# A change to a kernel

A Trainium2 kernel in raw Bass. Each change is traced through the code before it is run; then its result is given, and at the end why.

## The inputs

From the reference program:

~~~python
kernel_name = 'mk_flamingo_gated_d1_seqx_r8_3654a6'
~~~

The reference program's inputs, by name, type and shape:

~~~text
x: float32 [8, 128, 256]
ctx_2048: float32 [8, 128, 256]
g_xattn: float32 [1]
g_ffn: float32 [1]
L0_xattn_w: float32 [256]
L0_xattn_u: float32 [256]
L0_ffn_SU_ug: float32 [256]
L0_ffn_SU_dp: float32 [1024]
L0_ffn_Wscale_ug: float32 [2048]
L0_ffn_Wscale_dp: float32 [256]
L0_ffn_W_up: float32 [1024, 256]
L0_ffn_W_gate: float32 [1024, 256]
L0_ffn_W_down: float32 [256, 1024]
~~~

## The kernel

This version passes the check below. Parts that the changes do not touch are left out, as marked.

~~~python
from contextlib import ExitStack
import concourse.bass as bass
from concourse import mybir
F32 = mybir.dt.float32
F32R = mybir.dt.float32r
ALU = mybir.AluOpType
ACT = mybir.ActivationFunctionType
P = 128
NB = 8
C = 256
INTER = 1024
CT = C // P
JT = INTER // P
GB = 2
NG = NB // GB
GT = GB * P
PAD = P + 1
SLOTS = NG * JT
EPS = 1e-5
C_MAX, C_MIN = 56.0, -50.0
M_NEG, M_POS = 0.45, 0.05
SCALE_UG = C ** -0.5
SCALE_DP = INTER ** -0.5
V_W, V_U, V_SUG, V_SDP, V_SUP, V_SGATE, V_SOUT = 0, 2, 4, 6, 14, 22, 30
NV = 32
# ... lines 26 to 51 stand in the diff
            return stack.enter_context(nc.sbuf_tensor(name, shape, dt))
        def bank(name):
            return stack.enter_context(nc.psum_tensor(name, [P, 512], F32))
        def sem(name):
            return stack.enter_context(nc.semaphore(name))
        X = sb("X", [P, NB, C])
        V = sb("V", [P, NB, C])
        VR = sb("VR", [NV, P])
        VT = sb("VT", [P, NV])
        GATE = sb("GATE", [P, 2])
        TG = sb("TG", [P, 2])
        HI = sb("HI", [P, 2 * P])
        HP = sb("HP", [P, P], F32R)
        HN = sb("HN", [P, P], F32R)
        NI = sb("NI", [P, P], F32R)
        STEP = sb("STEP", [P, CT, GT])
        STEPR = sb("STEPR", [P, CT, GT], F32R)
# ... lines 69 to 74 stand in the diff
        MPOS = sb("MPOS", [P, CT])
        NEGM = sb("NEGM", [P, CT])
# ... lines 77 to 84 stand in the diff
        DN = sb("DN", [P, CT, JT, P])
        DB = sb("DB", [P, CT, JT, P])
        DTH = sb("DTH", [P, JT, C], F32R)
        DTL = sb("DTL", [P, JT, C], F32R)
        MH = sb("MH", [P, JT, C], F32R)
        ML = sb("ML", [P, JT, C], F32R)
        BS1, BS2 = (sb(n, [P, GB, 6]) for n in ("BS1", "BS2"))
        MV1, MV2 = (sb(n, [P, GB, 2]) for n in ("MV1", "MV2"))
        VE1, VE2, RS1, RS2 = (sb(n, [P, GB]) for n in ("VE1", "VE2", "RS1", "RS2"))
        XHAT = sb("XHAT", [P, GB, C])
        Z = sb("Z", [P, GB, C])
        EA = sb("EA", [P, NG, CT, GB, PAD])
        EV = sb("EV", [P, NG, CT, GB, PAD])
        SQ = sb("SQ", [P, CT, GB, PAD])
        SP_ = sb("SP_", [P, CT, GB, PAD])
        NUM, DEN, LND, R0, ERR, Y0, Y = (sb(n, [P, CT, GB, P]) for n in ("NUM", "DEN", "LND", "R0", "ERR", "Y0", "Y"))
        ZH = sb("ZH", [P, CT, GT], F32R)
        ZL = sb("ZL", [P, CT, GT], F32R)
        FH = sb("FH", [P, 2, CT, GT], F32R)
        FL = sb("FL", [P, 2, CT, GT], F32R)
        S = sb("S", [P, RING, GT])
        H = sb("H", [P, RING, GT])
        HH = sb("HH", [P, JT, GT], F32R)
        HL = sb("HL", [P, JT, GT], F32R)
        UG = [bank(f"UG{i}") for i in range(NBANKS)]
        OD = bank("OD")
        KZ = bank("KZ")
        VX = bank("VX")
        YB = bank("YB")
        IDENT = HI[:, P:2 * P]
        x_in = [sem(f"x{i}_in") for i in range(3)]
        ctx_in = [sem(f"ctx{i}_in") for i in range(3)]
# ... lines 117 to 129 stand in the diff
            "scanned", "mixed", "ln_ready", "r0_ready", "err_ready", "y0_ready", "y_ready", "y_turned"))
        x1_ready, stats2, mv2, ve2, rstd2, z_ready, z_turned, z_hi, z_lo, f_full, f_hi, f_lo = (sem(n) for n in (
            "x1_ready", "stats2", "mv2", "ve2", "rstd2", "z_ready", "z_turned", "z_hi", "z_lo", "f_full", "f_hi", "f_lo"))
        silu_ready, h_ready, h_hi, h_lo, down_full, out_ready = (sem(n) for n in (
            "silu_ready", "h_ready", "h_hi", "h_lo", "down_full", "out_ready"))
        x_v = x.rearrange("b p c -> p b c")
        ctx_v = ctx.rearrange("b p c -> p b c")
# ... lines 137 to 175 stand in the diff
        @block.sync
        def _(sp):
            def load_x(i):
                b = slice(GB * i, GB * (i + 1) if i < 2 else NB)
                sp.dma_start(X[:, b, :], x_v[:, b, :]).then_inc(x_in[i], 16)
            def load_ctx(i):
                b = slice(GB * i, GB * (i + 1) if i < 2 else NB)
                sp.dma_start(V[:, b, :], ctx_v[:, b, :]).then_inc(ctx_in[i], 16)
            load_x(0)
            sp.dma_start(VR[:, :], vecs).then_inc(vec_in, 16)
            sp.dma_start(HI[:, :], consts).then_inc(const_in, 16)
            sp.wait_ge(step_clear, 1)
            for r in (0, 32):
                sp.dma_start(STEP[r:r + CT, :, :].rearrange("p t n -> p (t n)"), steps).then_inc(step_in, 16)
            load_ctx(0)
            sp.dma_start(GATE[:, :], gates).then_inc(gate_in, 16)
            for h in range(2):
# ... lines 193 to 195 left out
                for m, w in enumerate((w_gate, w_up)):
                    j = slice(h * JT // 2, (h + 1) * JT // 2)
                    sp.dma_start(WN[:, m, j, :], w.rearrange("(t p) c -> p t c", p=P)[:, j, :]).then_inc(w_in[m, h], 16)
            for t in range(CT):
                sp.dma_start(DN[:, t, :, :], w_down.rearrange("(t p) (j q) -> p t j q", p=P, q=P)[:, t, :, :]).then_inc(wd_in[t], 16)
            load_x(2)
            load_ctx(2)
            for g in range(NG):
                sp.wait_ge(out_ready, g + 1)
                sp.dma_start(out_v[:, GB * g:GB * (g + 1), :], X[:, GB * g:GB * (g + 1), :]).then_inc(stored, 16)
            sp.wait_ge(stored, 16 * NG)
        @block.gpsimd
# ... lines 208 to 254 stand in the diff
                i.then_inc(a_ready, 1)
            def reciprocal(g):
                act.wait_ge(mixed, 2 * g + 1)
                act.activation(LND[:, :, :, :], DEN[:, :, :, :], ACT.Ln).then_inc(ln_ready, 1)
# ... lines 259 to 339 stand in the diff
                    i = dve.tensor_scalar(dst[:, b, :], X[:, GB * g + b, :], MV[:, b, 0:1], RS[:, b:b + 1], ALU.subtract, ALU.mult)
                i.then_inc(ready, 1)
            def stage(name, g):
                if name == "stats1":
# ... lines 344 to 382 stand in the diff
                                             scalar=2.0, in1=Y0[:, :, :, :].rearrange("p t b q -> p (t b q)"), op0=ALU.subtract,
                                             op1=ALU.mult).then_inc(y_ready, 1)
                elif name == "residual":
                    dve.wait_ge(y_turned, g + 1)
                    xg = X[:, GB * g:GB * (g + 1), :]
# ... lines 388 to 398 stand in the diff
                    i.then_inc(z_lo, 1)
                elif name == "fwht":
                    dve.wait_ge(f_hi, g + 1)
# ... lines 402 to 469 stand in the diff
                    dve.wait_ge(alpha, 2)
                if q >= RING:
# ... lines 472 to 490 stand in the diff
                            pe.matmul(KZ[:, t * GT + b * P:t * GT + (b + 1) * P], XHAT[:, b, t * P:(t + 1) * P], IDENT, is_transpose=True,
                                      start=(t == 0 and b == 0), stop=False, skip_group_check=True)
                    if g == 0:
                        pe.wait_ge(wplus, 3)
                        pe.wait_ge(steps_r, 1)
# ... lines 496 to 506 stand in the diff
                    i.then_inc(v_turned, 1)
                elif name == "y":
                    pe.wait_ge(y_ready, g + 1)
                    for b in range(GB):
                        for t in range(CT):
# ... lines 512 to 531 stand in the diff
            def prep(item):
# ... lines 533 to 538 stand in the diff
                    return
# ... lines 540 to 545 stand in the diff
                        src = WN[:, m, j0 + i, t * P:(t + 1) * P] if kind == "w" else DB[:, t, 2 * n + i, :]
                        a = pe.transpose(fill(item)[:, o:o + P], src, IDENT) if item not in LO_ON_ACT else pe.matmul(
                            fill(item)[:, o:o + P], src, IDENT, is_transpose=True, start=(o == 0), stop=False, skip_group_check=True)
# ... lines 549 to 581 stand in the diff
                    for t in range(CT):
                        for w, f in ((WTH, FH), (WTH, FL), (WTL, FH)):
                            a = pe.matmul(fill(("up", q))[:, m * GT:(m + 1) * GT], w[:, m, j, t, :], f[:, g % 2, t, :], start=(n == 0), stop=(n == 5))
                            n += 1
                a.then_inc(bank_full, 1)
            def down(q):
                g, j = divmod(q, JT)
# ... lines 589 to 611 stand in the diff
                down(q)
def hadamard(n):
    import numpy as np
# ... lines 615 to 618 left out
def kernel(**inputs):
# ... lines 620 to 622 left out
    flat = ("L0_xattn_w", "L0_xattn_u", "L0_ffn_SU_ug", "L0_ffn_SU_dp", "L0_ffn_Wscale_ug", "L0_ffn_Wscale_dp")
    arrays = {
        "x": np.ascontiguousarray(inputs["x"]),
        "ctx": np.ascontiguousarray(inputs["ctx_2048"]),
        "vecs": np.concatenate([np.asarray(inputs[n]) for n in flat]).reshape(NV, P),
        "gates": np.ascontiguousarray(np.broadcast_to(np.concatenate([np.asarray(inputs["g_xattn"]), np.asarray(inputs["g_ffn"])]), (P, 2))),
        "consts": np.ascontiguousarray(np.concatenate([hadamard(P), np.eye(P, dtype=np.float32)], axis=1)),
        "steps": np.kron(np.eye(CT, dtype=np.float32), np.tile(np.arange(P, dtype=np.float32), GB)),
# ... lines 631 to 640 left out
~~~

## The check

Each version is built for the chip and then run in the instruction-level simulator with its race detector on. The run must end, and the outputs must be finite and agree with the reference within bounds. A version can fail by a data race, a semaphore race, a deadlock, NaN or inf, wrong values, a read of memory that it has not written, or a refusal by the build. The simulator fills memory that was never written with NaN and refuses most reads of bytes that still belong to an earlier tile.

## Change 1, to the kernel above

~~~diff
--- before.py
+++ after.py
@@ -26,26 +26,48 @@
 NBANKS = 4
 LAG = 5
 RING = 4
-W_FILLS = [("w", n) for n in range(2 * JT // 2)]
-SLOT_FILLS = {1: [("d", 0), ("d", 1)], 2: [("d", 2), ("d", 3)], 3: [("m", 0), ("m", 1)], 4: [("m", 2), ("m", 3)]}
-ORDER = list(W_FILLS)
-for q in range(SLOTS):
-    ORDER += [("up", q)] + SLOT_FILLS.get(q, [])
+PE_STAGES = {
+    -1: [("keys", 0), ("values", 0), ("w", 0), ("w", 1), ("w_rest", 1), ("w", 2), ("w", 3), ("w_rest", 3), ("y", 0), ("keys", 1), ("w", 4), ("w", 5),
+         ("w_rest", 5), ("turn", 0), ("fwht", 0), ("w", 6), ("w", 7), ("w_rest", 7)],
+    0: [("values", 1)],
+    2: [("d", 0), ("d", 1)], 3: [("keys", 2), ("values", 2), ("d", 2), ("d", 3)], 4: [("y", 1), ("m", 0), ("m", 1)], 5: [("m", 2), ("m", 3)],
+    6: [("turn", 1)], 7: [("fwht", 1)],
+    10: [("keys", 3), ("values", 3)], 11: [("y", 2)], 14: [("turn", 2)], 15: [("fwht", 2)],
+    18: [("y", 3)], 20: [("turn", 3)], 22: [("fwht", 3)]}
+ACT_STAGES = {
+    -1: [("setup", 0), ("keys", 0), ("log_table", 0), ("w_hi", 0), ("recip", 0), ("w_hi", 1), ("w_lo", 1), ("w_hi", 2), ("w_hi", 3), ("w_lo", 3),
+         ("keys", 1), ("silu_table", 0), ("w_hi", 4), ("w_hi", 5), ("w_lo", 5), ("turn", 0), ("fwht", 0), ("w_hi", 6), ("w_hi", 7), ("w_lo", 7)],
+    1: [("scale", 1)],
+    2: [("d_hi", 0), ("d_hi", 1)], 3: [("exp_block", (1, 2)), ("d_hi", 2), ("d_hi", 3)], 4: [("m_hi", 0), ("m_hi", 1)], 5: [("m_hi", 2), ("m_hi", 3)],
+    6: [("turn", 1)], 7: [("fwht", 1)],
+    10: [("exp_block", (2, 3))], 14: [("turn", 2)], 15: [("fwht", 2)],
+    17: [("exp_block", (3, None))], 20: [("turn", 3)], 22: [("fwht", 3)]}
+DVE_STAGES = {
+    -1: [("stats1", 0), ("norm1", 0), ("setup", 0), ("scan_a", 0), ("mix_den", 0), ("av", 0), ("scan_av", 0), ("mix_num", 0), ("quotient", 0),
+         ("w_lo", 0), ("residual", 0), ("norm2", 0), ("stats1", 1), ("norm1", 1), ("w_lo", 2), ("turn", 0), ("w_lo", 4), ("fwht", 0), ("w_lo", 6)],
+    0: [("av", 1)], 1: [("fly", 0), ("fly", 1)], 2: [("fly", 2), ("scan_a", 1), ("mix_den", 1), ("d_lo", 0), ("d_lo", 1)],
+    3: [("scan_av", 1), ("mix_num", 1), ("stats1", 2), ("norm1", 2), ("d_lo", 2), ("d_lo", 3)], 4: [("quotient", 1), ("m_lo", 0), ("m_lo", 1)],
+    5: [("residual", 1), ("m_lo", 2), ("m_lo", 3), ("norm2", 1)], 6: [("turn", 1)], 7: [("av", 2), ("fwht", 1)],
+    8: [("scan_a", 2), ("mix_den", 2)], 9: [("stats1", 3), ("norm1", 3)], 10: [("scan_av", 2), ("mix_num", 2)], 11: [("quotient", 2)],
+    12: [("residual", 2)], 13: [("norm2", 2)], 14: [("av", 3), ("turn", 2)], 15: [("fwht", 2), ("scan_a", 3), ("mix_den", 3)],
+    16: [("scan_av", 3), ("mix_num", 3)], 18: [("quotient", 3)], 19: [("residual", 3), ("norm2", 3)], 20: [("turn", 3)], 22: [("fwht", 3)]}
+POOL_STAGES = {
+    -1: [("rstd1", 0), ("setup", 0), ("error", 0), ("rstd2", 0), ("scale", 0), ("fly", 0), ("rstd1", 1), ("fly", 1), ("fly", 2)],
+    2: [("rstd1", 2)], 3: [("error", 1)], 4: [("rstd2", 1)], 9: [("rstd1", 3)], 10: [("error", 2)], 11: [("rstd2", 2)],
+    17: [("error", 3)], 18: [("rstd2", 3)]}
+def stages(table):
+    return [item for q in range(-1, SLOTS) for item in table.get(q, [])]
+ORDER = []
+for q in range(-1, SLOTS):
+    if q >= 0:
+        ORDER.append(("up", q))
+    ORDER += [item for item in PE_STAGES.get(q, []) if item[0] in ("w", "d", "m")]
 INDEX = {item: n for n, item in enumerate(ORDER)}
-LO_ON_ACT = {("w", n) for n in (1, 3, 5, 7)}
-PE_SLOTS = {1: [("keys", 2)], 4: [("y", 1)], 6: [("turn", 1)], 7: [("fwht", 1)],
-            9: [("keys", 3)], 11: [("y", 2)], 13: [("turn", 2)], 14: [("fwht", 2)],
-            17: [("y", 3)], 19: [("turn", 3)], 20: [("fwht", 3)]}
-ACT_SLOTS = {2: [("exp_block", (1, 2))], 6: [("turn", 1)], 7: [("fwht", 1)],
-             9: [("exp_block", (2, 3))], 13: [("turn", 2)], 14: [("fwht", 2)],
-             15: [("exp_block", (3, None))], 19: [("turn", 3)], 20: [("fwht", 3)]}
-DVE_SLOTS = {0: [("stats1", 2), ("scan", 1)], 1: [("norm1", 2)], 2: [("av", 2)], 3: [("quotient", 1)], 4: [("residual", 1)],
-             5: [("norm2", 1)], 6: [("turn", 1)], 7: [("fwht", 1), ("stats1", 3)],
-             8: [("scan", 2), ("norm1", 3)], 9: [("av", 3)], 10: [("quotient", 2)], 11: [("residual", 2)],
-             12: [("norm2", 2)], 13: [("turn", 2), ("scan", 3)], 14: [("fwht", 2)],
-             16: [("quotient", 3)], 17: [("residual", 3)], 18: [("norm2", 3)], 19: [("turn", 3)], 20: [("fwht", 3)]}
-POOL_SLOTS = {0: [("rstd1", 2)], 3: [("quotient", 1)], 4: [("rstd2", 1)], 7: [("rstd1", 3)],
-              10: [("quotient", 2)], 11: [("rstd2", 2)], 16: [("quotient", 3)], 17: [("rstd2", 3)]}
+KZ_FILLS = [item for item in stages(PE_STAGES) if item[0] in ("keys", "turn")]
+VX_FILLS = [item for item in stages(PE_STAGES) if item[0] in ("values", "fwht")]
+HI_ON_ACT = [(name[0], n) for name, n in stages(ACT_STAGES) if name.endswith("_hi")]
+LO_ON_ACT = [(name[0], n) for name, n in stages(ACT_STAGES) if name.endswith("_lo")]
+LO_ON_DVE = [(name[0], n) for name, n in stages(DVE_STAGES) if name.endswith("_lo")]
 def build(nc, x, ctx, vecs, gates, consts, steps, w_up, w_gate, w_down, out):
     with ExitStack() as stack:
         def sb(name, shape, dt=F32):
@@ -69,6 +91,7 @@
         NEGW = sb("NEGW", [CT, P])
         WPLUS = sb("WPLUS", [P, P], F32R)
         DEC = sb("DEC", [P, CT])
+        NHALF = sb("NHALF", [P, GB])
         SUMU = sb("SUMU", [P, CT])
         CUR = sb("CUR", [P, CT])
         RATIO = sb("RATIO", [P, CT])
@@ -77,8 +100,6 @@
         D = sb("D", [P, CT, GB, PAD])
         ALPHA = sb("ALPHA", [P, JT])
         OUTS = sb("OUTS", [P, CT])
-        NHALF = sb("NHALF", [P, GB])
-        EPST = sb("EPST", [P, GB])
         WN = sb("WN", [P, 2, JT, C])
         WTH = sb("WTH", [P, 2, JT, CT, P], F32R)
         WTL = sb("WTL", [P, 2, JT, CT, P], F32R)
@@ -117,13 +138,14 @@
         const_in, vec_in, step_in, gate_in, stored = (sem(n) for n in ("const_in", "vec_in", "step_in", "gate_in", "stored"))
         w_in = {(m, h): sem(f"w{m}{h}_in") for m in range(2) for h in range(2)}
         wd_in = [sem(f"wd{t}_in") for t in range(CT)]
-        step_clear, plus_clear, pads, halves, d_clear = (sem(n) for n in ("step_clear", "plus_clear", "pads", "halves", "d_clear"))
+        step_clear, plus_clear, pads, d_clear, half = (sem(n) for n in ("step_clear", "plus_clear", "pads", "d_clear", "half"))
         vecs_turned, vecs_kept, tanh_gate, decay_ready, c_ready, m_ready, ratio_ready, decay_set = (sem(n) for n in (
             "vecs_turned", "vecs_kept", "tanh_gate", "decay_ready", "c_ready", "m_ready", "ratio_ready", "decay_set"))
         consts_r, wplus, steps_r, alpha, outs = (sem(n) for n in ("consts_r", "wplus", "steps_r", "alpha", "outs"))
         bank_full, rest_full = sem("bank_full"), sem("rest_full")
         bank_hi, lo_on_act, bank_read = sem("bank_hi"), sem("lo_on_act"), sem("bank_read")
-        wd_scaled, fly_pool, fly_dve = sem("wd_scaled"), sem("fly_pool"), sem("fly_dve")
+        wd_scaled = [sem(f"wd{t}_scaled") for t in range(CT)]
+        fly_pool, fly_dve = sem("fly_pool"), sem("fly_dve")
         stats1, mv1, ve1, rstd1, xhat, k_turned, v_turned, a_ready, av_ready = (sem(n) for n in (
             "stats1", "mv1", "ve1", "rstd1", "xhat", "k_turned", "v_turned", "a_ready", "av_ready"))
         scanned, mixed, ln_ready, r0_ready, err_ready, y0_ready, y_ready, y_turned = (sem(n) for n in (
@@ -137,39 +159,36 @@
         out_v = out.rearrange("b p c -> p b c")
         def fill(item):
             return UG[INDEX[item] % NBANKS]
-        def n_act_lo(upto):
-            return sum(i in LO_ON_ACT for i in ORDER[:upto])
-        def n_dve_read(upto):
-            return sum(i[0] != "up" and i not in LO_ON_ACT for i in ORDER[:upto])
+        def wait_lo(eng, item):
+            if item in LO_ON_ACT:
+                eng.wait_ge(lo_on_act, LO_ON_ACT.index(item) + 1)
+            else:
+                eng.wait_ge(bank_read, LO_ON_DVE.index(item) + 1)
         def wait_bank_free(eng, item):
-            n = INDEX[item] - NBANKS + 1
-            if n > 0:
-                last = ORDER[n - 1]
-                if last in LO_ON_ACT:
-                    eng.wait_ge(lo_on_act, n_act_lo(n))
-                elif last[0] == "up":
+            n = INDEX[item] - NBANKS
+            if n >= 0:
+                last = ORDER[n]
+                if last[0] == "up":
                     eng.wait_ge(h_ready, last[1] + 1)
                 else:
-                    eng.wait_ge(bank_read, n_dve_read(n))
+                    wait_lo(eng, last)
         def n_hi(item):
-            return sum(i[0] != "up" for i in ORDER[:INDEX[item] + 1])
+            return HI_ON_ACT.index(item) + 1
         def parts(item):
             kind, n = item
             if kind == "w":
                 m, j = n % 2, 2 * (n // 2)
                 return [t[:, m, j:j + 2, :, :].rearrange("p j t q -> p (j t q)") for t in (WTH, WTL)]
             return [t[:, 2 * n:2 * n + 2, :].rearrange("p j c -> p (j c)") for t in ((DTH, DTL) if kind == "d" else (MH, ML))]
-        def butterflies(eng, t, done):
-            def stage(step):
-                src, dst = (DN, DB) if step % 2 == 0 else (DB, DN)
-                s, d = (a[:, t, :, :].rearrange("p (n two h) q -> p n two (h q)", two=2, h=1 << step) for a in (src, dst))
-                if step == 0:
-                    eng.wait_ge(wd_scaled, t + 1)
-                else:
-                    eng.wait_ge(done, 2 * step)
-                eng.tensor_tensor(d[:, :, 0, :], s[:, :, 0, :], s[:, :, 1, :], ALU.add).then_inc(done, 1)
-                eng.tensor_tensor(d[:, :, 1, :], s[:, :, 0, :], s[:, :, 1, :], ALU.subtract).then_inc(done, 1)
-            return stage
+        def fly(eng, t, done, step):
+            src, dst = (DN, DB) if step % 2 == 0 else (DB, DN)
+            s, d = (a[:, t, :, :].rearrange("p (n two h) q -> p n two (h q)", two=2, h=1 << step) for a in (src, dst))
+            if step == 0:
+                eng.wait_ge(wd_scaled[t], 1)
+            else:
+                eng.wait_ge(done, 2 * step)
+            eng.tensor_tensor(d[:, :, 0, :], s[:, :, 0, :], s[:, :, 1, :], ALU.add).then_inc(done, 1)
+            eng.tensor_tensor(d[:, :, 1, :], s[:, :, 0, :], s[:, :, 1, :], ALU.subtract).then_inc(done, 1)
         def arrival(g):
             return min(g, 2)
         block = stack.enter_context(nc.Block())
@@ -208,47 +227,48 @@
         def _(pool):
             pool.memset(STEP[:, :, :], 0.0).then_inc(step_clear, 1)
             pool.memset(WPLUS[:, :].bitcast(F32), 0.0).then_inc(plus_clear, 1)
-            pool.memset(NHALF[:, :], -0.5).then_inc(halves, 1)
-            pool.memset(EPST[:, :], EPS).then_inc(halves, 1)
+            pool.memset(NHALF[:, :], -0.5).then_inc(half, 1)
             pool.memset(D[:, :, :, :], 0.0).then_inc(d_clear, 1)
             pool.memset(EA[:, :, :, :, 0:1], 0.0).then_inc(pads, 1)
             pool.memset(EV[:, :, :, :, 0:1], 0.0).then_inc(pads, 1)
             def stage(name, g):
-                if name in ("rstd1", "rstd2"):
-                    mv, MV, ve, VE, rs, RS = (mv1, MV1, ve1, VE1, rstd1, RS1) if name == "rstd1" else (mv2, MV2, ve2, VE2, rstd2, RS2)
-                    pool.wait_ge(mv, g + 1)
-                    pool.tensor_tensor(VE[:, :], MV[:, :, 1], EPST[:, :], ALU.add).then_inc(ve, 1)
+                if name == "setup":
+                    pool.wait_ge(d_clear, 1)
+                    pool.wait_ge(decay_ready, 2)
+                    for t in range(CT):
+                        pool.tensor_scalar(D[:, t, :, 1:PAD], D[:, t, :, 1:PAD], 1.0, DEC[:, t:t + 1], ALU.mult, ALU.add).then_inc(decay_set, 1)
+                    pool.wait_ge(tanh_gate, 2)
+                    pool.tensor_scalar(OUTS[:, :], VT[:, V_SOUT:V_SOUT + CT], TG[:, 1:2], 1.0, ALU.mult, ALU.mult).then_inc(outs, 1)
+                    pool.tensor_scalar(ALPHA[:, :], VT[:, V_SUP:V_SUP + JT], SCALE_DP, 1.0, ALU.mult, ALU.mult).then_inc(alpha, 1)
+                    pool.wait_ge(alpha, 1)
+                    pool.tensor_tensor(ALPHA[:, :], ALPHA[:, :], VT[:, V_SDP:V_SDP + JT], ALU.mult).then_inc(alpha, 1)
+                elif name in ("rstd1", "rstd2"):
+                    ve, VE, rstd, RS = (ve1, VE1, rstd1, RS1) if name == "rstd1" else (ve2, VE2, rstd2, RS2)
+                    pool.wait_ge(half, 1)
                     pool.wait_ge(ve, g + 1)
-                    pool.tensor_tensor(RS[:, :], VE[:, :], NHALF[:, :], ALU.pow).then_inc(rs, 1)
-                else:
+                    pool.tensor_tensor(RS[:, :], VE[:, :], NHALF[:, :], ALU.pow).then_inc(rstd, 1)
+                elif name == "error":
                     pool.wait_ge(r0_ready, g + 1)
-                    pool.tensor_tensor(Y0[:, :, :, :], NUM[:, :, :, :], R0[:, :, :, :], ALU.mult).then_inc(y0_ready, 1)
-            pool.wait_ge(halves, 2)
-            stage("rstd1", 0)
-            pool.wait_ge(d_clear, 1)
-            pool.wait_ge(decay_ready, 2)
-            for t in range(CT):
-                pool.tensor_scalar(D[:, t, :, 1:PAD], D[:, t, :, 1:PAD], 1.0, DEC[:, t:t + 1], ALU.mult, ALU.add).then_inc(decay_set, 1)
-            pool.wait_ge(tanh_gate, 2)
-            pool.tensor_scalar(OUTS[:, :], VT[:, V_SOUT:V_SOUT + CT], TG[:, 1:2], 1.0, ALU.mult, ALU.mult).then_inc(outs, 1)
-            pool.tensor_scalar(ALPHA[:, :], VT[:, V_SUP:V_SUP + JT], SCALE_DP, 1.0, ALU.mult, ALU.mult).then_inc(alpha, 1)
-            pool.wait_ge(alpha, 1)
-            pool.tensor_tensor(ALPHA[:, :], ALPHA[:, :], VT[:, V_SDP:V_SDP + JT], ALU.mult).then_inc(alpha, 1)
-            stage("rstd1", 1)
-            fly = butterflies(pool, 0, fly_pool)
-            fly(0)
-            stage("rstd2", 0)
-            fly(1)
-            fly(2)
-            for q in range(SLOTS):
-                pool.wait_ge(h_hi, q + 1)
-                pool.tensor_tensor(HL[:, q % JT, :], H[:, q % RING, :], HH[:, q % JT, :].bitcast(F32), ALU.subtract).then_inc(h_lo, 1)
-                for name, g in POOL_SLOTS.get(q, []):
+                    pool.tensor_tensor(ERR[:, :, :, :], DEN[:, :, :, :], R0[:, :, :, :], ALU.mult).then_inc(err_ready, 1)
+                elif name == "scale":
+                    pool.wait_ge(outs, 1)
+                    pool.wait_ge(wd_in[g], 16)
+                    pool.tensor_scalar(DN[:, g, :, :], DN[:, g, :, :], OUTS[:, g:g + 1], 1.0, ALU.mult, ALU.mult).then_inc(wd_scaled[g], 1)
+                elif name == "fly":
+                    fly(pool, 0, fly_pool, g)
+            for q in range(-1, SLOTS):
+                if q >= 0:
+                    pool.wait_ge(h_hi, q + 1)
+                    pool.tensor_tensor(HL[:, q % JT, :], H[:, q % RING, :], HH[:, q % JT, :].bitcast(F32), ALU.subtract).then_inc(h_lo, 1)
+                for name, g in POOL_STAGES.get(q, []):
                     stage(name, g)
         @block.scalar
         def _(act):
             def keys(g):
                 act.wait_ge(k_turned, g + 1)
+                if g == 0:
+                    act.wait_ge(m_ready, 2)
+                    act.wait_ge(pads, 1)
                 for t in range(CT):
                     i = act.activation(EA[:, g, t, :, 1:PAD], KZ[:, t * GT:(t + 1) * GT].rearrange("p (b q) -> p b q", b=GB),
                                        ACT.Exp, bias=NEGM[:, t:t + 1])
@@ -259,81 +279,78 @@
                 act.wait_ge(ln_ready, g + 1)
                 act.activation(R0[:, :, :, :], LND[:, :, :, :], ACT.Exp, scale=-1.0).then_inc(r0_ready, 1)
             def stage(name, g):
-                if name == "exp_block":
+                if name == "setup":
+                    act.preload_act_table_set("exp_and_others")
+                    act.wait_ge(const_in, 16)
+                    act.activation(HP[:, :], HI[:, 0:P], ACT.Copy).then_inc(consts_r, 1)
+                    act.activation(HN[:, :], HI[:, 0:P], ACT.Copy, scale=-1.0).then_inc(consts_r, 1)
+                    act.activation(NI[:, :], IDENT, ACT.Copy, scale=-1.0).then_inc(consts_r, 1)
+                    act.wait_ge(decay_ready, 1)
+                    act.activation(DEC[:, :], DEC[:, :], ACT.Exp).then_inc(decay_ready, 1)
+                    act.wait_ge(gate_in, 16)
+                    act.activation(TG[:, 0:1], GATE[:, 0:1], ACT.Tanh, scale=-1.0).then_inc(tanh_gate, 1)
+                    act.activation(TG[:, 1:2], GATE[:, 1:2], ACT.Tanh).then_inc(tanh_gate, 1)
+                    act.wait_ge(c_ready, 3)
+                    act.activation(RATIO[:, :], CUR[:, :], ACT.Exp).then_inc(ratio_ready, 1)
+                elif name == "keys":
+                    keys(g)
+                elif name == "recip":
+                    reciprocal(g)
+                elif name == "log_table":
+                    act.preload_act_table_set("natural_log_exp_and_others")
+                elif name == "silu_table":
+                    act.preload_act_table_set("silu_and_others")
+                elif name == "exp_block":
                     act.preload_act_table_set("natural_log_exp_and_others")
                     reciprocal(g[0])
                     if g[1] is not None:
                         keys(g[1])
                     act.preload_act_table_set("silu_and_others")
+                elif name == "scale":
+                    act.wait_ge(outs, 1)
+                    act.wait_ge(wd_in[g], 16)
+                    act.activation(DN[:, g, :, :], DN[:, g, :, :], ACT.Copy, scale=OUTS[:, g:g + 1]).then_inc(wd_scaled[g], 1)
+                elif name.endswith("_hi"):
+                    item = (name[0], g)
+                    act.wait_ge(bank_full, INDEX[item] + 1)
+                    act.activation(parts(item)[0], fill(item)[:, :], ACT.Copy).then_inc(bank_hi, 1)
+                elif name.endswith("_lo"):
+                    item = (name[0], g)
+                    act.wait_ge(rest_full, LO_ON_ACT.index(item) + 1)
+                    act.activation(parts(item)[1], fill(item)[:, :], ACT.Copy).then_inc(lo_on_act, 1)
                 elif name == "turn":
                     act.wait_ge(z_turned, g + 1)
                     for t in range(CT):
-                        i = act.activation(ZH[:, t, :], KZ[:, t * GT:(t + 1) * GT], ACT.Copy, scale=VT[:, V_SUG + t:V_SUG + t + 1])
-                    i.then_inc(z_hi, 1)
+                        act.activation(ZH[:, t, :], KZ[:, t * GT:(t + 1) * GT], ACT.Copy, scale=VT[:, V_SUG + t:V_SUG + t + 1]).then_inc(z_hi, 1)
                 elif name == "fwht":
                     act.wait_ge(f_full, g + 1)
                     act.activation(FH[:, g % 2, :, :], VX[:, :].rearrange("p (t n) -> p t n", t=CT), ACT.Copy, scale=SCALE_UG).then_inc(f_hi, 1)
-            def prep_hi(item):
-                act.wait_ge(bank_full, INDEX[item] + 1)
-                act.activation(parts(item)[0], fill(item)[:, :], ACT.Copy).then_inc(bank_hi, 1)
-            def prep_lo(item):
-                act.wait_ge(rest_full, n_act_lo(INDEX[item] + 1))
-                act.activation(parts(item)[1], fill(item)[:, :], ACT.Copy).then_inc(lo_on_act, 1)
-            def prep(n):
-                prep_hi(W_FILLS[n])
-                prep_hi(W_FILLS[n + 1])
-                prep_lo(W_FILLS[n + 1])
-            act.preload_act_table_set("exp_and_others")
-            act.wait_ge(gate_in, 16)
-            act.activation(TG[:, 0:1], GATE[:, 0:1], ACT.Tanh, scale=-1.0).then_inc(tanh_gate, 1)
-            act.activation(TG[:, 1:2], GATE[:, 1:2], ACT.Tanh).then_inc(tanh_gate, 1)
-            act.preload_act_table_set("natural_log_exp_and_others")
-            act.wait_ge(decay_ready, 1)
-            act.activation(DEC[:, :], DEC[:, :], ACT.Exp).then_inc(decay_ready, 1)
-            act.wait_ge(c_ready, 3)
-            act.activation(RATIO[:, :], CUR[:, :], ACT.Exp).then_inc(ratio_ready, 1)
-            act.wait_ge(m_ready, 2)
-            act.wait_ge(pads, 1)
-            keys(0)
-            prep(0)
-            prep_hi(W_FILLS[2])
-            reciprocal(0)
-            prep_hi(W_FILLS[3])
-            prep_lo(W_FILLS[3])
-            keys(1)
-            act.wait_ge(outs, 1)
-            act.wait_ge(wd_in[0], 16)
-            act.activation(DN[:, 0, :, :], DN[:, 0, :, :], ACT.Copy, scale=OUTS[:, 0:1]).then_inc(wd_scaled, 1)
-            prep(4)
-            act.preload_act_table_set("silu_and_others")
-            stage("turn", 0)
-            act.wait_ge(wd_in[1], 16)
-            act.activation(DN[:, 1, :, :], DN[:, 1, :, :], ACT.Copy, scale=OUTS[:, 1:2]).then_inc(wd_scaled, 1)
-            stage("fwht", 0)
-            prep(6)
             def hi(q):
                 act.wait_ge(h_ready, q + 1)
                 act.activation(HH[:, q % JT, :], H[:, q % RING, :], ACT.Copy).then_inc(h_hi, 1)
-            for q in range(SLOTS):
+            def gate(q):
                 j = q % JT
                 act.wait_ge(bank_full, INDEX["up", q] + 1)
                 act.activation(S[:, q % RING, :], fill(("up", q))[:, 0:GT], ACT.Silu, scale=VT[:, V_SGATE + j:V_SGATE + j + 1]).then_inc(silu_ready, 1)
                 if q:
                     hi(q - 1)
-                for item in SLOT_FILLS.get(q, []):
-                    prep_hi(item)
-                for name, g in ACT_SLOTS.get(q, []):
+            for q in range(-1, SLOTS):
+                if q >= 0:
+                    gate(q)
+                for name, g in ACT_STAGES.get(q, []):
                     stage(name, g)
             hi(SLOTS - 1)
         @block.vector
         def _(dve):
-            def statistics(g, BS, stats, MV, mv):
+            def statistics(g, BS, stats, MV, mv, VE, ve):
                 for b in range(GB):
                     dve.bn_stats(BS[:, b, :], X[:, GB * g + b, :]).then_inc(stats, 1)
                 dve.wait_ge(stats, (g + 1) * GB)
                 for b in range(GB):
                     i = dve.bn_aggr(MV[:, b, :], BS[:, b, :])
                 i.then_inc(mv, 1)
+                dve.wait_ge(mv, g + 1)
+                dve.tensor_scalar(VE[:, :], MV[:, :, 1], EPS, None, ALU.add).then_inc(ve, 1)
             def normalise(g, dst, MV, RS, rstd, ready):
                 dve.wait_ge(rstd, g + 1)
                 for b in range(GB):
@@ -344,39 +361,43 @@
                     dve.wait_ge(x_in[arrival(g)], 16)
                     if g:
                         dve.wait_ge(xhat, g)
-                    statistics(g, BS1, stats1, MV1, mv1)
+                    statistics(g, BS1, stats1, MV1, mv1, VE1, ve1)
                 elif name == "norm1":
                     if g:
                         dve.wait_ge(k_turned, g)
                     normalise(g, XHAT, MV1, RS1, rstd1, xhat)
                 elif name == "av":
+                    if g == 0:
+                        dve.wait_ge(pads, 2)
                     dve.wait_ge(v_turned, g + 1)
                     dve.wait_ge(a_ready, g + 1)
                     dve.tensor_tensor(EV[:, g, :, :, 1:PAD].rearrange("p t b q -> p (t b) q"), EA[:, g, :, :, 1:PAD].rearrange("p t b q -> p (t b) q"),
                                       VX[:, :].rearrange("p (n q) -> p n q", q=P), ALU.mult).then_inc(av_ready, 1)
-                elif name == "scan":
+                elif name in ("scan_a", "scan_av"):
+                    n, ready, src, dst = (0, a_ready, EA, SQ) if name == "scan_a" else (1, av_ready, EV, SP_)
+                    if g == 0:
+                        dve.wait_ge(decay_set, 2)
+                    else:
+                        dve.wait_ge(mixed, 2 * g - 1 + n)
+                    dve.wait_ge(ready, g + 1)
                     flat = "p t b q -> p (t b q)"
-                    if g:
-                        dve.wait_ge(mixed, 2 * g)
-                    for src, dst in ((EA, SQ), (EV, SP_)):
-                        if src is EV:
-                            dve.wait_ge(av_ready, g + 1)
-                        dve.tensor_tensor_scan(dst[:, :, :, :].rearrange(flat), D[:, :, :, :].rearrange(flat), src[:, g, :, :, :].rearrange(flat),
-                                               0.0, ALU.mult, ALU.add).then_inc(scanned, 1)
-                    if g:
+                    dve.tensor_tensor_scan(dst[:, :, :, :].rearrange(flat), D[:, :, :, :].rearrange(flat), src[:, g, :, :, :].rearrange(flat),
+                                           0.0, ALU.mult, ALU.add).then_inc(scanned, 1)
+                elif name in ("mix_den", "mix_num"):
+                    n, dst, cur, state = (0, DEN, EA, SQ) if name == "mix_den" else (1, NUM, EV, SP_)
+                    if g == 0:
+                        dve.wait_ge(ratio_ready, 1)
+                    else:
                         dve.wait_ge(y_ready, g)
-                    for n, (dst, cur, state) in enumerate(((DEN, EA, SQ), (NUM, EV, SP_))):
-                        dve.wait_ge(scanned, 2 * g + n + 1)
-                        for t in range(CT):
-                            i = dve.scalar_tensor_tensor(out=dst[:, t, :, :], in0=cur[:, g, t, :, 1:PAD], scalar=RATIO[:, t:t + 1],
-                                                         in1=state[:, t, :, 0:P], op0=ALU.mult, op1=ALU.add)
-                        i.then_inc(mixed, 1)
+                    dve.wait_ge(scanned, 2 * g + n + 1)
+                    for t in range(CT):
+                        i = dve.scalar_tensor_tensor(out=dst[:, t, :, :], in0=cur[:, g, t, :, 1:PAD], scalar=RATIO[:, t:t + 1],
+                                                     in1=state[:, t, :, 0:P], op0=ALU.mult, op1=ALU.add)
+                    i.then_inc(mixed, 1)
                 elif name == "quotient":
                     dve.wait_ge(r0_ready, g + 1)
-                    dve.tensor_tensor(ERR[:, :, :, :], DEN[:, :, :, :], R0[:, :, :, :], ALU.mult).then_inc(err_ready, 1)
-                    if g == 0:
-                        dve.wait_ge(mixed, 2)
-                        dve.tensor_tensor(Y0[:, :, :, :], NUM[:, :, :, :], R0[:, :, :, :], ALU.mult).then_inc(y0_ready, 1)
+                    dve.wait_ge(mixed, 2 * g + 2)
+                    dve.tensor_tensor(Y0[:, :, :, :], NUM[:, :, :, :], R0[:, :, :, :], ALU.mult).then_inc(y0_ready, 1)
                     dve.wait_ge(err_ready, g + 1)
                     dve.wait_ge(y0_ready, g + 1)
                     dve.scalar_tensor_tensor(out=Y[:, :, :, :].rearrange("p t b q -> p (t b q)"), in0=ERR[:, :, :, :].rearrange("p t b q -> p (t b q)"),
@@ -388,11 +409,11 @@
                     dve.scalar_tensor_tensor(out=xg, in0=YB[:, :].rearrange("p (b c) -> p b c", b=GB), scalar=TG[:, 0:1], in1=xg,
                                              op0=ALU.mult, op1=ALU.add).then_inc(x1_ready, 1)
                     dve.wait_ge(x1_ready, g + 1)
-                    statistics(g, BS2, stats2, MV2, mv2)
+                    statistics(g, BS2, stats2, MV2, mv2, VE2, ve2)
                 elif name == "norm2":
                     normalise(g, Z, MV2, RS2, rstd2, z_ready)
                 elif name == "turn":
-                    dve.wait_ge(z_hi, g + 1)
+                    dve.wait_ge(z_hi, CT * (g + 1))
                     for t in range(CT):
                         i = dve.scalar_tensor_tensor(out=ZL[:, t, :], in0=KZ[:, t * GT:(t + 1) * GT], scalar=VT[:, V_SUG + t:V_SUG + t + 1],
                                                      in1=ZH[:, t, :].bitcast(F32), op0=ALU.mult, op1=ALU.subtract)
@@ -402,68 +423,41 @@
                     dve.scalar_tensor_tensor(out=FL[:, g % 2, :, :].rearrange("p t n -> p (t n)"), in0=VX[:, :], scalar=SCALE_UG,
                                              in1=FH[:, g % 2, :, :].rearrange("p t n -> p (t n)").bitcast(F32),
                                              op0=ALU.mult, op1=ALU.subtract).then_inc(f_lo, 1)
-            def prep_lo(item):
-                if item in LO_ON_ACT:
-                    return
-                dve.wait_ge(bank_hi, n_hi(item))
-                hi, lo = parts(item)
-                dve.tensor_tensor(lo, fill(item)[:, :], hi.bitcast(F32), ALU.subtract).then_inc(bank_read, 1)
-            stage("stats1", 0)
-            dve.wait_ge(vecs_turned, 1)
-            dve.tensor_copy(VT[:, :], YB[:, 0:NV]).then_inc(vecs_kept, 1)
-            dve.wait_ge(vec_in, 16)
-            dve.tensor_scalar(NEGW[:, :], VR[V_W:V_W + CT, :], 0.0, -1.0, ALU.max, ALU.mult).then_inc(wplus, 1)
-            dve.wait_ge(vecs_kept, 1)
-            dve.tensor_scalar(SUMU[:, :], VT[:, V_W:V_W + CT], 0.0, None, ALU.max).then_inc(c_ready, 1)
-            dve.tensor_scalar(DEC[:, :], VT[:, V_W:V_W + CT], 0.0, None, ALU.min).then_inc(decay_ready, 1)
-            stage("norm1", 0)
-            dve.wait_ge(c_ready, 1)
-            dve.tensor_tensor(SUMU[:, :], SUMU[:, :], VT[:, V_U:V_U + CT], ALU.add).then_inc(c_ready, 1)
-            dve.wait_ge(wplus, 1)
-            dve.wait_ge(plus_clear, 1)
-            dve.tensor_copy(WPLUS[0:CT, :], NEGW[:, :]).then_inc(wplus, 1)
-            dve.wait_ge(c_ready, 2)
-            dve.tensor_scalar(CUR[:, :], SUMU[:, :], C_MAX, C_MIN, ALU.min, ALU.max).then_inc(c_ready, 1)
-            dve.wait_ge(wplus, 2)
-            dve.tensor_tensor(WPLUS[32:32 + CT, :], NEGW[:, :], WPLUS[0:CT, :].bitcast(F32), ALU.subtract).then_inc(wplus, 1)
-            dve.wait_ge(c_ready, 3)
-            dve.tensor_scalar(MPOS[:, :], CUR[:, :], 0.0, -M_POS, ALU.max, ALU.mult).then_inc(m_ready, 1)
-            dve.wait_ge(step_in, 32)
-            dve.tensor_copy(STEPR[:, :, :], STEP[:, :, :]).then_inc(steps_r, 1)
-            dve.wait_ge(m_ready, 1)
-            dve.scalar_tensor_tensor(out=NEGM[:, :], in0=CUR[:, :], scalar=-M_NEG, in1=MPOS[:, :], op0=ALU.mult, op1=ALU.add).then_inc(m_ready, 1)
-            dve.wait_ge(const_in, 16)
-            dve.tensor_copy(HP[:, :], HI[:, 0:P]).then_inc(consts_r, 1)
-            dve.tensor_scalar(HN[:, :], HI[:, 0:P], -1.0, None, ALU.mult).then_inc(consts_r, 1)
-            dve.tensor_scalar(NI[:, :], HI[:, P:2 * P], -1.0, None, ALU.mult).then_inc(consts_r, 1)
-            dve.wait_ge(pads, 2)
-            stage("av", 0)
-            dve.wait_ge(decay_set, 2)
-            dve.wait_ge(ratio_ready, 1)
-            stage("scan", 0)
-            stage("stats1", 1)
-            stage("quotient", 0)
-            stage("norm1", 1)
-            prep_lo(W_FILLS[0])
-            stage("residual", 0)
-            prep_lo(W_FILLS[2])
-            stage("norm2", 0)
-            stage("av", 1)
-            prep_lo(W_FILLS[4])
-            stage("turn", 0)
-            fly = butterflies(dve, 1, fly_dve)
-            fly(0)
-            stage("fwht", 0)
-            prep_lo(W_FILLS[6])
-            fly(1)
-            fly(2)
+                elif name == "fly":
+                    fly(dve, 1, fly_dve, g)
+                elif name.endswith("_lo"):
+                    item = (name[0], g)
+                    dve.wait_ge(bank_hi, n_hi(item))
+                    hi, lo = parts(item)
+                    dve.tensor_tensor(lo, fill(item)[:, :], hi.bitcast(F32), ALU.subtract).then_inc(bank_read, 1)
+            def setup():
+                dve.wait_ge(vecs_turned, 1)
+                dve.tensor_copy(VT[:, :], YB[:, 0:NV]).then_inc(vecs_kept, 1)
+                dve.wait_ge(vec_in, 16)
+                dve.tensor_scalar(NEGW[:, :], VR[V_W:V_W + CT, :], 0.0, -1.0, ALU.max, ALU.mult).then_inc(wplus, 1)
+                dve.wait_ge(vecs_kept, 1)
+                dve.tensor_scalar(DEC[:, :], VT[:, V_W:V_W + CT], 0.0, None, ALU.min).then_inc(decay_ready, 1)
+                dve.wait_ge(wplus, 1)
+                dve.wait_ge(plus_clear, 1)
+                dve.tensor_copy(WPLUS[0:CT, :], NEGW[:, :]).then_inc(wplus, 1)
+                dve.tensor_scalar(SUMU[:, :], VT[:, V_W:V_W + CT], 0.0, None, ALU.max).then_inc(c_ready, 1)
+                dve.wait_ge(wplus, 2)
+                dve.tensor_tensor(WPLUS[32:32 + CT, :], NEGW[:, :], WPLUS[0:CT, :].bitcast(F32), ALU.subtract).then_inc(wplus, 1)
+                dve.wait_ge(step_in, 32)
+                dve.tensor_copy(STEPR[:, :, :], STEP[:, :, :]).then_inc(steps_r, 1)
+                dve.wait_ge(c_ready, 1)
+                dve.tensor_tensor(SUMU[:, :], SUMU[:, :], VT[:, V_U:V_U + CT], ALU.add).then_inc(c_ready, 1)
+                dve.wait_ge(c_ready, 2)
+                dve.tensor_scalar(CUR[:, :], SUMU[:, :], C_MAX, C_MIN, ALU.min, ALU.max).then_inc(c_ready, 1)
+                dve.wait_ge(c_ready, 3)
+                dve.tensor_scalar(MPOS[:, :], CUR[:, :], 0.0, -M_POS, ALU.max, ALU.mult).then_inc(m_ready, 1)
+                dve.wait_ge(m_ready, 1)
+                dve.scalar_tensor_tensor(out=NEGM[:, :], in0=CUR[:, :], scalar=-M_NEG, in1=MPOS[:, :], op0=ALU.mult, op1=ALU.add).then_inc(m_ready, 1)
             def out(g):
                 dve.wait_ge(down_full, g + 1)
                 xg = X[:, GB * g:GB * (g + 1), :]
                 dve.tensor_tensor(xg, OD[:, :].rearrange("p (b c) -> p b c", b=GB), xg, ALU.add).then_inc(out_ready, 1)
-            for q in range(SLOTS):
-                if q >= JT + LAG and (q - LAG) % JT == 0:
-                    out((q - LAG) // JT - 1)
+            def hidden(q):
                 j = q % JT
                 dve.wait_ge(silu_ready, q + 1)
                 if q == 0:
@@ -472,19 +466,27 @@
                     dve.wait_ge(h_lo, q - RING + 1)
                 dve.scalar_tensor_tensor(out=H[:, q % RING, :], in0=S[:, q % RING, :], scalar=ALPHA[:, j:j + 1], in1=fill(("up", q))[:, GT:2 * GT],
                                          op0=ALU.mult, op1=ALU.mult).then_inc(h_ready, 1)
-                for item in SLOT_FILLS.get(q, []):
-                    prep_lo(item)
-                for name, g in DVE_SLOTS.get(q, []):
-                    stage(name, g)
+            for q in range(-1, SLOTS):
+                if q >= JT + LAG and (q - LAG) % JT == 0:
+                    out((q - LAG) // JT - 1)
+                if q >= 0:
+                    hidden(q)
+                for name, g in DVE_STAGES.get(q, []):
+                    if name == "setup":
+                        setup()
+                    else:
+                        stage(name, g)
             out(NG - 1)
         @block.tensor
         def _(pe):
+            def wait_read(item, fills):
+                n = fills.index(item)
+                if n:
+                    name, g = fills[n - 1]
+                    pe.wait_ge({"keys": a_ready, "turn": z_lo, "values": av_ready, "fwht": f_lo}[name], g + 1)
             def stage(name, g):
                 if name == "keys":
-                    if g:
-                        pe.wait_ge(a_ready, g)
-                    if g > 1:
-                        pe.wait_ge(z_lo, g - 1)
+                    wait_read(("keys", g), KZ_FILLS)
                     pe.wait_ge(xhat, g + 1)
                     for t in range(CT):
                         for b in range(GB):
@@ -496,11 +498,9 @@
                     for t in range(CT):
                         i = pe.matmul(KZ[:, t * GT:(t + 1) * GT], WPLUS[:, :], STEPR[:, t, :], start=False, stop=True, skip_group_check=True)
                     i.then_inc(k_turned, 1)
+                elif name == "values":
                     pe.wait_ge(ctx_in[arrival(g)], 16)
-                    if g:
-                        pe.wait_ge(av_ready, g)
-                    if g > 1:
-                        pe.wait_ge(f_lo, g - 1)
+                    wait_read(("values", g), VX_FILLS)
                     for t in range(CT):
                         for b in range(GB):
                             i = pe.transpose(VX[:, t * GT + b * P:t * GT + (b + 1) * P], V[:, GB * g + b, t * P:(t + 1) * P], IDENT)
@@ -512,20 +512,21 @@
                             i = pe.transpose(YB[:, b * C + t * P:b * C + (t + 1) * P], Y[:, t, b, :], IDENT)
                     i.then_inc(y_turned, 1)
                 elif name == "turn":
-                    pe.wait_ge(a_ready, min(g + 2, NG))
+                    wait_read(("turn", g), KZ_FILLS)
                     pe.wait_ge(z_ready, g + 1)
                     for t in range(CT):
                         for b in range(GB):
                             i = pe.transpose(KZ[:, t * GT + b * P:t * GT + (b + 1) * P], Z[:, b, t * P:(t + 1) * P], IDENT)
                     i.then_inc(z_turned, 1)
                 elif name == "fwht":
-                    pe.wait_ge(av_ready, min(g + 2, NG))
-                    pe.wait_ge(z_hi, g + 1)
+                    wait_read(("fwht", g), VX_FILLS)
                     for o in range(CT):
                         for n, part in enumerate((ZH, ZL)):
                             if n == 1 and o == 0:
                                 pe.wait_ge(z_lo, g + 1)
                             for t in range(CT):
+                                if n == 0 and o == 0:
+                                    pe.wait_ge(z_hi, CT * g + t + 1)
                                 i = pe.matmul(VX[:, o * GT:(o + 1) * GT], (HN if o and t else HP)[:, :], part[:, t, :],
                                               start=(n == 0 and t == 0), stop=(n == 1 and t == CT - 1))
                     i.then_inc(f_full, 1)
@@ -533,6 +534,9 @@
                 kind, n = item
                 wait_bank_free(pe, item)
                 if kind == "m":
+                    if n == 0:
+                        pe.wait_ge(consts_r, 3)
+                    wait_lo(pe, ("d", n))
                     for h, part in enumerate((DTH, DTL)):
                         i = pe.matmul(fill(item)[:, :], HP[:, :], part[:, 2 * n:2 * n + 2, :].rearrange("p j c -> p (j c)"), start=(h == 0), stop=(h == 1))
                     i.then_inc(bank_full, 1)
@@ -540,6 +544,9 @@
                 m, j0 = n % 2, 2 * (n // 2)
                 if kind == "w":
                     pe.wait_ge(w_in[m, j0 // (JT // 2)], 16)
+                elif n == 0:
+                    pe.wait_ge(fly_pool, 6)
+                    pe.wait_ge(fly_dve, 6)
                 for i in range(2):
                     for t in range(CT):
                         o = (i * CT + t) * P
@@ -549,33 +556,15 @@
                 a.then_inc(bank_full, 1)
             def take_hi_off(item):
                 pe.wait_ge(bank_hi, n_hi(item))
+                pe.wait_ge(consts_r, 3)
                 pe.matmul(fill(item)[:, :], NI[:, :], parts(item)[0], start=False, stop=True, skip_group_check=True).then_inc(rest_full, 1)
-            def prep_pair(n):
-                prep(W_FILLS[n])
-                prep(W_FILLS[n + 1])
-                take_hi_off(W_FILLS[n + 1])
-            pe.wait_ge(const_in, 16)
-            pe.wait_ge(vec_in, 16)
-            pe.transpose(YB[:, 0:NV], VR[:, :], HI[0:NV, P:P + NV]).then_inc(vecs_turned, 1)
-            stage("keys", 0)
-            pe.wait_ge(consts_r, 3)
-            prep_pair(0)
-            prep(W_FILLS[2])
-            prep(W_FILLS[3])
-            stage("y", 0)
-            take_hi_off(W_FILLS[3])
-            stage("keys", 1)
-            prep_pair(4)
-            stage("turn", 0)
-            stage("fwht", 0)
-            prep_pair(6)
             def up(q):
                 g, j = divmod(q, JT)
                 if j == 0:
                     pe.wait_ge(f_lo, g + 1)
-                if q == 0:
-                    pe.wait_ge(lo_on_act, n_act_lo(len(W_FILLS)))
-                    pe.wait_ge(bank_read, n_dve_read(len(W_FILLS)))
+                if q < JT and j % 2 == 0:
+                    wait_lo(pe, ("w", j))
+                    wait_lo(pe, ("w", j + 1))
                 wait_bank_free(pe, ("up", q))
                 for m in range(2):
                     n = 0
@@ -589,23 +578,27 @@
                 pe.wait_ge(h_lo, q + 1)
                 if j == 0 and g:
                     pe.wait_ge(out_ready, g)
-                if q == 0:
-                    pe.wait_ge(bank_read, n_dve_read(INDEX["m", JT // 2 - 1] + 1))
+                if q < JT and j % 2 == 0:
+                    wait_lo(pe, ("m", j // 2))
                 for b in range(GB):
                     for n, (h, m) in enumerate(((HH, MH), (HH, ML), (HL, MH))):
                         a = pe.matmul(OD[:, b * C:(b + 1) * C], h[:, j, b * P:(b + 1) * P], m[:, j, :],
                                       start=(j == 0 and b == 0 and n == 0), stop=(j == JT - 1 and n == 2), skip_group_check=True)
                 if j == JT - 1:
                     a.then_inc(down_full, 1)
-            for q in range(SLOTS):
-                up(q)
-                for item in SLOT_FILLS.get(q, []):
-                    if item == ("d", 0):
-                        pe.wait_ge(fly_pool, 6)
-                        pe.wait_ge(fly_dve, 6)
-                    prep(item)
-                for name, g in PE_SLOTS.get(q, []):
-                    stage(name, g)
+            pe.wait_ge(const_in, 16)
+            pe.wait_ge(vec_in, 16)
+            pe.transpose(YB[:, 0:NV], VR[:, :], HI[0:NV, P:P + NV]).then_inc(vecs_turned, 1)
+            for q in range(-1, SLOTS):
+                if q >= 0:
+                    up(q)
+                for name, g in PE_STAGES.get(q, []):
+                    if name == "w_rest":
+                        take_hi_off(("w", g))
+                    elif name in ("w", "d", "m"):
+                        prep((name, g))
+                    else:
+                        stage(name, g)
                 if q >= LAG:
                     down(q - LAG)
             for q in range(SLOTS - LAG, SLOTS):
~~~

### Trace

**Step 1, the hunks in order.**
- Constants: the `*_SLOTS` tables become `PE_STAGES`, `ACT_STAGES`, `DVE_STAGES` and `POOL_STAGES`. `ORDER`, `KZ_FILLS`, `VX_FILLS`, `HI_ON_ACT`, `LO_ON_ACT` and `LO_ON_DVE` derive from them.
- Buffers: `NHALF` moves and `EPST` goes.
- Semaphores: `halves` becomes `half`, and `wd_scaled` becomes one per `t`.
- Helpers: `wait_lo`, `wait_bank_free`, `n_hi`, `fly`.
- Pool: setup moved into a stage, `error` instead of Y0, `scale` for `DN` t=0.
- ACT: writes `HP`/`HN`/`NI`, has a new order of exp and tanh, and increments `z_hi` per `t`.
- DVE: computes `VE` itself, splits the scan into four stages, computes Y0, and has a new setup order.
- PE: `keys` and `values` are separate, `wait_read` guards `KZ`/`VX`, and the fly, consts and lo waits move into `prep`, `take_hi_off`, `up` and `down`.

**Step 2, bank order.** `ORDER` is w0..w7 at 0..7, up0 8, up1 9, up2 10, d0 11, d1 12, up3 13, d2 14, d3 15, up4 16, m0 17, m1 18, up5 19, m2 20, m3 21, up6 22. PE issues fills in that order, so `bank_full` equal to `INDEX+1` names the right fill. Samples of `wait_bank_free`:
- w4 waits on w0, `bank_read` 1.
- w5 waits on w1, `lo_on_act` 1.
- up0 waits on w4, `bank_read` 3.
- d0 waits on w7, `lo_on_act` 4.
- d3 waits on d0, `bank_read` 5.
- m3 waits on m0, `bank_read` 9.
- up8 (24) waits on m2, `bank_read` 11.

DVE's lo order is w0, w2, w4, w6, d0..d3, m0..m3, so these counts match. `bank_hi` on ACT runs w0..w7, d0..d3, m0..m3, as `HI_ON_ACT.index` says. `rest_full` rises for w1, w3, w5, w7, the order of `LO_ON_ACT`.

**Step 3, is the prologue a deadlock?** Pool's `rstd1` 0 needs only `half` and `ve1` 1, the latter from DVE's `stats1`. DVE `norm1` 0 then gives `xhat`, and setup gives `decay_ready` 1, `wplus` 3, `steps_r`, `c_ready` 3 and `m_ready` 2. ACT setup waits on `decay_ready` 1 and `c_ready` 3, neither of which needs ACT. Pool setup waits on `decay_ready` 2 and `tanh_gate` 2, both from ACT setup.
- PE keys 0, ACT keys 0, DVE `scan_a` 0 (`decay_set` 2), `mix_den` 0 (`ratio_ready`), ACT `recip` 0 (`mixed` 1), Pool `error` 0 and DVE `quotient` 0 follow.
- PE w0..w3 need no free bank. ACT's `w_lo` 1 needs `w_rest` 1, which needs `bank_hi` 2, already issued. PE `y` 0 releases residual 0, then Pool `rstd2` 0 and DVE `norm2` 0.
- `stats1` 1 then raises `ve1` to 2. Pool reaches `rstd1` 1 after `scale` 0 and `fly` 0, which need only `outs` and `wd_in[0]`. `norm1` 1 releases keys 1.
- PE w4 needs `w_lo` 0, done. `w_rest` 5 needs ACT `w_hi` 5. Turn 0 and fwht 0 precede w6, which needs `w_lo` 2, placed before DVE's turn 0.

The prologue runs through.

**Step 4, the slots.**
- Slot 1: ACT `scale` 1 comes after gate(1), so DVE `fly` 0 gets `wd_scaled[1]`. Slot 2: d0 waits for `fly_dve` 6, completed by `fly` 2 ahead of `d_lo`.
- Slot 3: PE keys 2 waits on `xhat` 3. DVE needs Pool `rstd1` 2, behind `h_hi` 3, raised in ACT gate(3); up3 precedes keys 2.
- Slot 4: `y` 1 waits on quotient 1, which needs Pool `error` 1 behind `h_hi` 4. ACT gate(4) follows `exp_block` and uses up4, issued before `y` 1.
- Slot 9: DVE `norm1` 3 needs Pool's same-slot `rstd1` 3 behind `h_hi` 10, raised in gate(10). up10 needs only `h_ready` 7, and hidden(9) is already done. It advances.
- Slot 11: Pool `rstd2` 2 waits for residual 2 at DVE slot 12. hidden(12) needs `h_lo` 9, already met.
- Slot 13: `out(0)` waits on `down(7)`, issued at PE slot 12 with `h_lo` 8. Slot 19: `norm2` 3 needs `h_hi` 19 from gate(19), whose up19 follows `y` 3.
- Slot 22: fwht 3 precedes up24, which waits on `f_lo` 4. `out(2)` at slot 29 and the tail `out(3)` come after their downs.

No cycle appears.

**Step 5, `KZ` and `VX`.** `KZ_FILLS` is keys0, keys1, turn0, keys2, turn1, keys3, turn2, turn3. `VX_FILLS` is v0, f0, v1, v2, f1, v3, f2, f3. f1 waits on `av_ready` 3, which DVE `av` 2 raises at slot 7 before its own fwht 1. v3 waits on `f_lo` 2, and f3 on `f_lo` 3. `z_lo` and `f_lo` each follow ACT's read, since DVE waits on `z_hi` and `f_hi` first. So each bank's last reader is covered, as the Trainium skill's PSUM page demands for engines sharing a bank.

**Step 6, `z_hi` per half.** PE waits `CT * g + t + 1`, so ZH t=0 is read after count 2g+1. DVE reads `KZ` only at `CT * (g + 1)`, after both ACT reads. The increments come from ACT alone, which the skill's ScalarE queue text calls strict FIFO. The next overwrite of ZH follows `z_turned`, issued on PE after the previous fwht. Closed.

**Step 7, lost waits around tanh.** Could residual 0 read `TG` early, now that `decay_ready` 2 comes before tanh? Pool waits `pool.wait_ge(tanh_gate, 2)` before `error` 0, and DVE's quotient waits `err_ready`. That orders the read.

**Step 8, softmax buffers.** `scan_a` g waits `mixed` 2g-1 and `scan_av` waits 2g, matching the `mix_den` and `mix_num` that read SQ and SP_. `mix_den` and `mix_num` wait `y_ready` g, which follows `err_ready` and `r0_ready`, so DEN, NUM, R0 and ERR are free. `scanned` counts 1, 2, 3, 4 in table order. ACT waits `pads` 1 and `m_ready` 2, and DVE `av` 0 waits `pads` 2. Y0 moves to DVE behind `mixed` 2g+2.

**Step 9, statistics.** DVE waits `mv` before writing `VE`. The prior `VE1` read by Pool is ended by the `xhat` wait. For `VE2`, `norm2` g-1 waited `rstd2`. The write-after-read on RS1 and RS2 closes likewise through `ve`.

**Step 10, weights.** up j even waits w j and w j+1, which cover m=0 and m=1 for j and j+1. m n waits d n; `down` j waits m j//2, rows 2n and 2n+1. `HP`, `HN` and `NI` are written by ACT before `consts_r` 3, waited in `take_hi_off` 1, ahead of fwht 0. Lo implies hi in each case. `fly` ends in `DB` after step 2, the buffer `prep` reads.

**Step 11, legality and tables.** Pool touches no PSUM: `DN`, `DEN`, `R0`, `ERR`, `VE` are SBUF. Each two-input DVE instruction added has one PSUM input at most. `WPLUS[32:...]` takes both inputs from quadrant 0. Exp and Tanh sit under `exp_and_others`, Ln and keys 1 under the log set, Silu after `silu_table`. Memory shrinks by `EPST`. Lines 193 to 195, with the second arrival's loads, are not shown.

**Step 12, weighing.** No fault stands. The riskiest new access is DVE's read of `TG` in residual 0, closed by `pool.wait_ge(tanh_gate, 2)` followed by `err_ready`. The next riskiest is reuse of `VX` by fwht 1, closed by `av_ready` 3. The forecast is a pass.

Verdict before the run: it passes the check (chance of passing: 88 in 100).

### Result

The version passed the check.

## Why change 1 passed

A near version deadlocked:

~~~text
DeadlockException: Deadlock detected!
simulate(): machine quiescent with 13 timeline(s) still parked — deadlock:
  Core 0: ACT waits for PE, PE waits for ACT.
  Core 0: ACT is stuck at I-258 (Activation, kernel.py:334): bank_full (Sem135) is 8 and must be >= 9. PE I-941 (Matmult, kernel.py:573) would add 1, but comes 15 instructions after I-924, where PE is stuck; 39 more instructions would add to it.
  Core 0: PE is stuck at I-924 (EventSemaphore, just before kernel.py:560): bank_hi (Sem137) is 7 and must be >= 8. ACT I-260 (Activation, kernel.py:316) would add 1, but comes 1 instruction after I-258, where ACT is stuck; 8 more instructions would add to it.
[cut]
~~~

From that version to this one:

~~~diff
--- before.py
+++ after.py
@@ -37,6 +37,6 @@
 ACT_STAGES = {
     -1: [("setup", 0), ("keys", 0), ("log_table", 0), ("w_hi", 0), ("recip", 0), ("w_hi", 1), ("w_lo", 1), ("w_hi", 2), ("w_hi", 3), ("w_lo", 3),
-         ("keys", 1), ("silu_table", 0), ("w_hi", 4), ("w_hi", 5), ("w_lo", 5), ("turn", 0), ("fwht", 0), ("w_hi", 6)],
-    0: [("w_hi", 7), ("w_lo", 7)], 1: [("scale", 1)],
+         ("keys", 1), ("silu_table", 0), ("w_hi", 4), ("w_hi", 5), ("w_lo", 5), ("turn", 0), ("fwht", 0), ("w_hi", 6), ("w_hi", 7), ("w_lo", 7)],
+    1: [("scale", 1)],
     2: [("d_hi", 0), ("d_hi", 1)], 3: [("exp_block", (1, 2)), ("d_hi", 2), ("d_hi", 3)], 4: [("m_hi", 0), ("m_hi", 1)], 5: [("m_hi", 2), ("m_hi", 3)],
     6: [("turn", 1)], 7: [("fwht", 1)],
~~~

The place that could most easily break is the handshake between PE and ACT over w7. PE's last items before `("up", 0)` are `("w", 6), ("w", 7), ("w_rest", 7)`. `take_hi_off` waits on `bank_hi` for `n_hi(("w", 7))`, which is `HI_ON_ACT.index` + 1 = 8. ACT is an in-order stream, so the eighth hi copy must stand before `gate(0)`, which waits on `bank_full` for `INDEX["up", 0] + 1` = 9. In this version the `-1` entry of `ACT_STAGES` ends with `("w_hi", 6), ("w_hi", 7), ("w_lo", 7)`, so `bank_hi` reaches 8 first.

The near version put `("w_hi", 7), ("w_lo", 7)` in slot 0. The loop runs `gate(q)` before the stages of slot `q`, so ACT stood at `bank_full` "is 8 and must be >= 9", while PE stood at `bank_hi` "is 7 and must be >= 8". ACT's increment came one instruction after its own stuck point, and PE's came 15 after its own. Neither engine could move. The rule is in the code: per-engine program order plus the two waits; the message confirms the values.

On a chip. No chip run of this version is shown, and a pass in the simulator leaves that open.

The trace in hindsight. The forecast was right. Steps 2 and 3 bear on the deciding order: step 2 states `bank_hi` runs w0..w7 in ACT's order and puts up0 at index 8. Step 3, however, stops its walk at w6 and concludes "The prologue runs through" without walking w7, `w_rest` 7 and `gate(0)`, the very place where the near version locked.

Step 12 ranks `TG` and `VX` as riskiest and does not name this handshake. Recounted: eight w fills give `bank_full` 8, up0 needs 9, and `w_rest` 7 needs `bank_hi` 8. The pass bears out, for the simulator, the finding of step 4 that no cycle appears. Step 11 notes that the loads in lines 193 to 195 are not shown; nothing rests on a guess at them.

To carry over. When per-engine stage tables are rewritten, check for each item that the copy another engine waits on is issued before its own engine blocks on that other engine's next product. Walk the last items before slot 0 as carefully as the first, since `gate(q)` runs before slot q's stages.
